# A change to a kernel

A Trainium2 kernel in Tile for eight cores. Each change is traced through the code before it is run; then its result is given, and at the end why.

## The inputs

From the reference program:

~~~python
kernel_name = 'mk_prb_d2_jaxref_r8_40acb0'
~~~

The reference program's inputs, by name, type and shape, before any split over the cores:

~~~text
L0_attn_x: bfloat16 [4, 512, 128]
L0_attn_W_disp: bfloat16 [128, 256]
L0_attn_W_val: bfloat16 [128, 128]
L0_attn_rel_pos_emb: bfloat16 [64, 16]
L0_attn_W_strain: bfloat16 [16, 16]
L0_attn_W_pos: bfloat16 [16, 16]
L0_attn_W_bond: bfloat16 [16, 1]
L0_attn_W_dmg: bfloat16 [16, 16]
L0_attn_b_dmg: bfloat16 [16]
L0_attn_W_dmg_out: bfloat16 [16, 1]
L0_attn_b_dmg_out: bfloat16 [1]
L0_attn_W_cproj: bfloat16 [128, 128]
L0_ffn_scale: bfloat16 [128]
L0_ffn_gate_w: bfloat16 [16, 128]
L0_ffn_gate_b: bfloat16 [16]
L0_ffn_mlp1_w: bfloat16 [16, 256, 128]
L0_ffn_mlp1_b: bfloat16 [16, 256]
L0_ffn_mlp2_w: bfloat16 [16, 128, 128]
L0_ffn_mlp2_b: bfloat16 [16, 128]
L1_attn_w_qkv: bfloat16 [128, 384]
L1_attn_w_out: bfloat16 [128, 128]
L1_ffn_rw1: bfloat16 [128, 512]
L1_ffn_rb1: bfloat16 [512]
L1_ffn_rw2: bfloat16 [512, 8]
L1_ffn_rb2: bfloat16 [8]
L1_ffn_W1: bfloat16 [8, 128, 512]
L1_ffn_b1: bfloat16 [8, 512]
L1_ffn_W2: bfloat16 [8, 512, 128]
L1_ffn_b2: bfloat16 [8, 128]
~~~

## The kernel

This version passes the check below. Parts that the changes do not touch are left out, as marked.

~~~python
from concourse import mybir
import concourse.bass as bass
from concourse.libnrt import PhysicalAddress, get_dma_mask_from_physical, logical_to_physical_core_id
AF = mybir.ActivationFunctionType
ALU = mybir.AluOpType
AX = mybir.AxisListType
ET = mybir.EngineType
BF = mybir.dt.bfloat16
F32 = mybir.dt.float32
I32 = mybir.dt.int32
PSUM = bass.MemoryType.PSUM
T = 512
W = 64
NH = 8
NEG = -1.0e30
EPS = 1e-5
DB = 16
VE = 72
SAFE_F2 = 32.0
def input_shard_spec():
    batch = ("core_a", "core_b")
    return {
        "L0_attn_x": (batch, None, None),
        "L0_attn_W_disp": (None, "hbm"),
        "L0_attn_W_val": (None, "hbm"),
        "L0_attn_W_cproj": ("hbm", None),
        "L0_ffn_mlp1_w": ("hbm", None, None),
        "L0_ffn_mlp1_b": ("hbm", None),
        "L0_ffn_mlp2_w": ("hbm", None, None),
        "L0_ffn_mlp2_b": ("hbm", None),
    }
def kernel(tc, ins, outs):
    nc = tc.nc
    with (
        tc.tile_pool(name="sb", bufs=1) as sb,
        tc.tile_pool(name="ps", bufs=1, space=PSUM) as ps,
    ):
        recv = [sb.tile([128, 2, 128] if g == 0 else [128, 1, 128], BF, name=f"recv{g}") for g in range(3)]
        gath = [sb.tile([128, 2, 4, 128], BF, name=f"gath{j}") for j in range(2)]
# ... lines 40 to 44 left out
def _peer(arm, rank):
    base = arm.logical - arm.logical % 8
    return PhysicalAddress.from_phys(logical_to_physical_core_id(base + rank, arm.node_id_4), node_id=arm.node_id_4)
def _send(cc, dst, src, sem, arm, rank):
    pa = _peer(arm, rank)
    mask = get_dma_mask_from_physical(arm.pa.phys, pa.phys)
    cc.remote_dma(dst, src, remote_sem=sem, pid=pa.pnc, routing_id=pa.rid, dma_engine_mask=mask)
    return bin(mask).count("1")
def _body(tc, nc, I, out, sb, ps, recv, gath, cc):
    half_v = nc.vector.partition_id() % 2
    half_s = nc.sync.partition_id() % 2
    valD = nc.dram_tensor("valD", [(W - 1) + T, VE], BF)
    rD = nc.dram_tensor("rD", [8, T], BF)
    x1D = nc.dram_tensor("x1D", [T, 128], F32)
    def t_(shape, dt, name, **kw):
        return sb.tile(shape, dt, name=name, **kw)
    def pm(dt=F32, n=512):
        return ps.tile([128, n], dt, name="pm", tag="pm", bufs=2)
    q0, q1 = nc.sync, nc.scalar
    x_sb = t_([128, 4, 128], BF, "x_sb")
    q0.dma_start(out=x_sb[:], in_=I("L0_attn_x")[0].rearrange("(k p) c -> p k c", p=128))
    wdisp = t_([128, 128], BF, "wdisp")
    q1.dma_start(out=wdisp[:], in_=I("L0_attn_W_disp")[:, :])
    wstr = t_([128, 16], BF, "wstr")
    q1.dma_start(out=wstr[:], in_=I("L0_attn_W_strain")[:, :].unsqueeze(0).to_broadcast([8, 16, 16]))
    wdmg = t_([128, 16], BF, "wdmg")
    q1.dma_start(out=wdmg[:], in_=I("L0_attn_W_dmg")[:, :].unsqueeze(0).to_broadcast([8, 16, 16]))
    vecs = t_([128, 3], BF, "vecs")
    q0.dma_start(out=vecs[:, 0:1], in_=I("L0_attn_W_bond")[:, :].unsqueeze(0).to_broadcast([8, 16, 1]))
    q0.dma_start(out=vecs[:, 1:2], in_=I("L0_attn_W_dmg_out")[:, :].unsqueeze(0).to_broadcast([8, 16, 1]))
    q0.dma_start(out=vecs[:, 2:3], in_=I("L0_attn_b_dmg")[:].unsqueeze(0).unsqueeze(2).to_broadcast([8, 16, 1]))
    wpos = t_([16, 8, 16], BF, "wpos")
    q0.dma_start(out=wpos[:], in_=I("L0_attn_W_pos")[:, :].unsqueeze(1).to_broadcast([16, 8, 16]))
    rel = t_([64, 16], BF, "rel")
    q0.dma_start(out=rel[:], in_=I("L0_attn_rel_pos_emb")[:, :])
    wval = t_([128, 64], BF, "wval")
    q0.dma_start(out=wval[:], in_=I("L0_attn_W_val")[:, :])
    bdo = t_([128, 1], BF, "bdo")
    q0.dma_start(out=bdo[:], in_=I("L0_attn_b_dmg_out")[:].unsqueeze(0).to_broadcast([128, 1]))
    gw = t_([16, 128], BF, "gw")
    q0.dma_start(out=gw[:], in_=I("L0_ffn_gate_w")[:, :])
    gb = t_([128, 16], BF, "gb")
    q0.dma_start(out=gb[:], in_=I("L0_ffn_gate_b")[:].unsqueeze(0).to_broadcast([128, 16]))
    fsc = t_([128, 1], BF, "fsc")
    q0.dma_start(out=fsc[:], in_=I("L0_ffn_scale")[:].unsqueeze(1))
    m1 = t_([128, 1024], BF, "m1")[:].rearrange("p (a b) -> p a b", a=8)
    q0.dma_start(out=m1, in_=I("L0_ffn_mlp1_w")[:, :, :].rearrange("e (i two) c -> i e two c", two=2)[:, :, 0, :])
    b1r = t_([8, 256], BF, "b1r")
    q0.dma_start(out=b1r[:], in_=I("L0_ffn_mlp1_b")[:, :])
    m2 = t_([128, 1024], BF, "m2")[:].rearrange("p (a b) -> p a b", a=8)
    q0.dma_start(out=m2, in_=I("L0_ffn_mlp2_w")[:, :, :].rearrange("e o i -> o e i"))
    b2r = t_([8, 128], BF, "b2r")
    q0.dma_start(out=b2r[:], in_=I("L0_ffn_mlp2_b")[:, :])
    wcp = t_([64, 128], BF, "wcp")
    q0.dma_start(out=wcp[:], in_=I("L0_attn_W_cproj")[:, :])
    wqkv = t_([128, 384], BF, "wqkv")
    q0.dma_start(out=wqkv[:], in_=I("L1_attn_w_qkv")[:, :])
    wout = t_([128, 128], BF, "wout")
    q0.dma_start(out=wout[:], in_=I("L1_attn_w_out")[:, :])
    rw1 = t_([128, 512], BF, "rw1")
    q0.dma_start(out=rw1[:], in_=I("L1_ffn_rw1")[:, :])
    rw2 = t_([128, 4, 8], BF, "rw2")
    q0.dma_start(out=rw2[:], in_=I("L1_ffn_rw2")[:, :].rearrange("(k p) e -> p k e", p=128))
    bias1 = t_([36, 128], BF, "bias1")
    q0.dma_start(out=bias1[0:32, :], in_=I("L1_ffn_b1")[:, :].rearrange("e (k f) -> (e k) f", f=128))
    q0.dma_start(out=bias1[32:36, :], in_=I("L1_ffn_rb1")[:].rearrange("(k f) -> k f", f=128))
    rb2 = t_([1, 8], BF, "rb2")
    q0.dma_start(out=rb2[:], in_=I("L1_ffn_rb2")[:].unsqueeze(0))
    fb1 = t_([8, 512], BF, "fb1")
    q0.dma_start(out=fb1[:], in_=I("L1_ffn_b1")[:, :])
    fb2 = t_([8, 128], BF, "fb2")
    q0.dma_start(out=fb2[:], in_=I("L1_ffn_b2")[:, :])
    ident = t_([128, 128], BF, "ident")
    mask8 = t_([128, 8], BF, "mask8")
    nhalf = t_([128, 4], F32, "nhalf")
    zer = t_([64, VE], BF, "zer")
    zrow = t_([1, 512], BF, "zrow")
    nident = t_([128, 128], BF, "nident")
    BDs = t_([128, 8, 16], BF, "BDs")
    BDd = t_([128, 8, 16], BF, "BDd")
    vec32 = t_([128, 3], F32, "vec32")
    wb = t_([128, 8], BF, "wb")
# ... lines 127 to 139 left out
    RT = t_([128, 64], F32, "RT")
# ... lines 141 to 143 left out
    with tc.manual_schedule(engines={ET.DVE, ET.Pool, ET.PE, ET.Activation}):
        nc.gpsimd.memset(ident[:], 1.0)
        nc.gpsimd.affine_select(out=ident[:], in_=ident[:], pattern=[[-1, 128]], compare_op=ALU.is_equal,
                                fill=0.0, base=0, channel_multiplier=1)
        nc.gpsimd.memset(mask8[:], 1.0)
        nc.gpsimd.affine_select(out=mask8[:], in_=mask8[:], pattern=[[-16, 8]], compare_op=ALU.is_ge,
                                fill=0.0, base=0, channel_multiplier=1)
        nc.gpsimd.affine_select(out=mask8[:], in_=mask8[:], pattern=[[16, 8]], compare_op=ALU.is_ge,
                                fill=0.0, base=15, channel_multiplier=-1)
        nc.vector.memset(nhalf[:], -0.5)
# ... lines 154 to 157 left out
        nc.vector.memset(Adb[:, 0:64], 0.0)
        nc.vector.tensor_scalar(nident[:], ident[:], -1.0, None, ALU.mult)
        pw = pm(BF, 128)
        nc.tensor.transpose(pw[:, 0:128], wdisp[:], ident[:])
        for k in range(4):
            nc.vector.bn_stats(st[:, k, :], x_sb[:, k, :])
# ... lines 164 to 184 left out
        pA = ps.tile([128, 2, T], F32, name="pA", tag="D", bufs=2)
# ... lines 186 to 204 left out
    q0.dma_start(out=valD[0:63, :], in_=zer[0:63, :])
    AR = t_([128, W, T], BF, "AR")
    def r_add(d):
        eng = nc.vector if d % 8 in (0, 3, 6) or d >= 60 else nc.gpsimd
        eng.tensor_scalar(AR[:, d, :], Ab[:, d + 1:d + 1 + T], RT[:, d:d + 1], 1.0, ALU.add, ALU.mult)
    def window(d, n_d, t, n_t):
        a = Adb[:]
        return bass.AP(tensor=a.tensor, offset=a.offset + t + 1 + d, ap=[list(a.ap[0]), [1, n_d], [1, n_t]])
    def stream(t0, nt, ds, nd, lb, ld, radd=False):
        half = nd // 2
        for d0 in ds:
# ... lines 216 to 218 left out
            G = g_[:].rearrange("p (d t) -> p d t", d=nd)
            for u in range(2):
                P_ = ps.tile([128, 1024], F32, name="P", tag="D", bufs=2)
                P = P_[:].rearrange("p (d t) -> p d t", d=half)
# ... lines 223 to 238 left out
            G = g_[:].rearrange("p (d t) -> p d t", d=nd)
# ... lines 240 to 250 left out
    last_gelu = [None]
    def seg_banks():
        return (ps.tile([128, 512], F32, name="lb", tag="lb"), ps.tile([128, 512], F32, name="ld", tag="ld"))
    def softhead(g, lb, ld, half=None, d0=0, d1=W):
        if g not in Dl:
            Dl[g] = t_([128, 1024], F32, "D", bufs=2)
        tz = t_([128, 512], F32, "tz", bufs=2)
        sl = slice(d0 * 8, d1 * 8)
        nc.scalar.activation(tz[:, sl], ld[:, sl], AF.Tanh, bias=hbo[:, 0:1], scale=0.5)
        if half is None:
            nc.vector.scalar_tensor_tensor(Dl[g][:, sl], tz[:, sl], -5.0, lb[:, sl], ALU.mult, ALU.add)
        else:
            o = Dl[g][:].rearrange("p (c x) -> p c x", c=2)[:, :, half * 256:(half + 1) * 256]
            nc.vector.scalar_tensor_tensor(o, tz[:].rearrange("p (c x) -> p c x", c=2), -5.0,
                                           lb[:].rearrange("p (c x) -> p c x", c=2), ALU.mult, ALU.add)
    mpart = {}
    def softmax_part(g, d0, d1):
        m = t_([128, 8], F32, f"mp{len(mpart)}")
        nc.vector.tensor_reduce(m[:], Dl[g][:, d0 * 8:d1 * 8].rearrange("p (d h) -> p h d", h=8), AX.X, ALU.max)
        mpart[len(mpart)] = m
    def soft_w(g):
        ks = ((0, 1), (2,), (3,))[g]
        n = len(ks)
        L = Dl[g][:, 0:512 * n].rearrange("p (c d h) -> p c d h", c=n, h=8)
# ... lines 275 to 286 left out
    def soft_pr(w3, k, q, nq):
        PR = t_([128, 32, VE], BF, "PR", bufs=2)
        for u in range(nq):
            n = 32 // nq
            us = slice(u * n, u * n + n)
            ds = slice(q * 32 + u * n, q * 32 + u * n + n)
            nc.vector.tensor_tensor(PR[:, us].rearrange("p d (e h) -> p d e h", e=9),
                                    vw[k][:, ds].rearrange("p d (e h) -> p d e h", e=9),
                                    w3[:, ds].unsqueeze(2).to_broadcast([128, n, 9, 8]), ALU.mult)
        return PR
    def soft_av(pav, PR, q, d0=0, d1=32):
        for d in range(d0, d1):
            nc.tensor.matmul(pav[:, 0:VE], ident[:], PR[:, d, :], start=(q == 0 and d == 0), stop=(q == 1 and d == 31))
    def soft_at(pav):
        ri = t_([128, 8], F32, "ri", bufs=2)
        nc.vector.reciprocal(ri[:], pav[:, 64:72])
        at = t_([128, 64], BF, "at0", bufs=2)
        nc.vector.tensor_tensor(at[:].rearrange("p (h e) -> p e h", h=8),
                                pav[:, 0:64].rearrange("p (e h) -> p e h", e=8),
                                ri[:].unsqueeze(1).to_broadcast([128, 8, 8]), ALU.mult)
        pat = pm(BF, 128)
        nc.tensor.transpose(pat[0:64, 0:128], at[:], ident[:])
        return pat
    def soft_atT(pat):
        atT = t_([64, 128], BF, "atT", bufs=2)
        nc.vector.tensor_copy(atT[:], pat[0:64, 0:128])
        pc = pm()
        nc.tensor.matmul(pc[:, 0:128], atT[:], wcp[:], start=True, stop=True)
        return pc
    def soft_part(pc, k):
        nc.vector.tensor_tensor(part[:, k, :], pc[:, 0:128], ffo[:, k, :], ALU.add)
        nc.gpsimd.tensor_tensor(xx[:, k, :], xx[:, k, :], part[:, k, :], ALU.add)
    def softrest(g):
        ks = ((0, 1), (2,), (3,))[g]
        for k, w3 in zip(ks, soft_w(g)):
            pav = pm()
            for q in range(2):
                soft_av(pav, soft_pr(w3, k, q, 2), q)
            soft_part(soft_atT(soft_at(pav)), k)
# ... lines 326 to 328 left out
    def pair_half(hf):
        lb, ld = seg_banks()
        b0 = (1 - hf) * 32
        def at_(bank):
            return lambda c, d: bank[:, c * 256 + (d - b0) * 8:c * 256 + (d - b0) * 8 + 8]
        stream(0, 256, (b0 + 24, b0 + 16, b0 + 8, b0), 8, at_(lb), at_(ld), radd=True)
        return lb, ld, 1 - hf
    def chunk_stream(k, ds, banks):
        lb, ld = banks
        stream(k * 128, 128, ds, 16, lambda c, d: lb[:, d * 8:d * 8 + 8], lambda c, d: ld[:, d * 8:d * 8 + 8])
# ... lines 339 to 346 left out
    q0.dma_start(out=valD[63:, :].rearrange("(k p) f -> p k f", p=128), in_=vsb[:])
# ... lines 348 to 351 left out
        q0.dma_start(out=v[:].rearrange("p a b -> p (a b)"), in_=src)
# ... lines 353 to 378 left out
    for k in range(4):
        nc.vector.max(mx[:, k, :], g[:, k, :])
    gm = t_([128, 4, 16], F32, "gm")
    nc.vector.tensor_tensor(gm[:], g[:], mx[:, :, 3:4].to_broadcast([128, 4, 16]), ALU.is_ge)
# ... lines 383 to 385 left out
    nc.scalar.activation(ge[:], gd[:], AF.Tanh, scale=-0.5)
    nc.vector.tensor_scalar(ge[:], ge[:], 1.0, None, ALU.add)
    gr = t_([128, 4, 16], F32, "gr")
    nc.vector.reciprocal(gr[:], ge[:])
    nc.vector.tensor_scalar(gr[:], gr[:], 2.0, -1.0, ALU.mult, ALU.add)
    nc.vector.tensor_tensor(gr[:], gr[:], gm[:], ALU.mult)
    gs = t_([128, 4], F32, "gs")
# ... lines 393 to 395 left out
    rt = t_([128, 4, 16], BF, "rt")
    nc.vector.tensor_tensor(rt[:], gr[:], gi[:].unsqueeze(2).to_broadcast([128, 4, 16]), ALU.mult)
    ro = t_([128, 4, 8], BF, "ro")
    nc.vector.tensor_copy(ro[:], rt[:, :, bass.ds(half_v * 8, 8)])
    prt = pm(BF, 512)
    for k in range(4):
        nc.tensor.transpose(prt[0:8, k * 128:(k + 1) * 128], ro[:, k, :], ident[:])
    rT = t_([8, T], BF, "rT")
    nc.vector.tensor_copy(rT[:], prt[0:8, :])
    q0.dma_start(out=rD[:, :], in_=rT[:])
    m1T = t_([128, 8, 128], BF, "m1T")
    m2T = t_([128, 8, 128], BF, "m2T")
    for src, dst, sc_ in ((m1, m1T, 1.0), (m2, m2T, 4.0)):
        for q in range(2):
            p_ = pm(BF, 512)
            for j in range(4):
                nc.tensor.transpose(p_[:, j * 128:(j + 1) * 128], src[:, q * 4 + j, :], ident[:])
            nc.vector.tensor_scalar(dst[:, q * 4:q * 4 + 4, :].rearrange("p a b -> p (a b)"), p_[:], sc_, None, ALU.mult)
    pb1 = pm(BF, 128)
    nc.tensor.transpose(pb1[:, 0:8], b1r[:].rearrange("e (i two) -> e two i", two=2)[:, 0, :], ident[0:8, 0:8])
    b1T = t_([128, 8], F32, "b1T")
    nc.vector.tensor_copy(b1T[:], pb1[:, 0:8])
    hrs, ths = [], []
    def ffn_half(q):
        rbc = t_([128, 4, T], BF, "rbc")
        q0.dma_start(out=rbc[:], in_=rD[q * 4:q * 4 + 4, :].unsqueeze(0).to_broadcast([128, 4, T]))
        hs = t_([128, 4, T], BF, "hs")
        for e in range(4):
            p_ = pm()
            nc.tensor.matmul(p_[:], m1T[:, q * 4 + e, :], tT[:], start=True, stop=True)
            nc.vector.tensor_scalar(hs[:, e, :], p_[:], b1T[:, q * 4 + e:q * 4 + e + 1], 7.0, ALU.add, ALU.min)
        hr_ = t_([128, 4, T], BF, "hrs", bufs=2)
        nc.vector.tensor_tensor(hr_[:], hs[:], rbc[:], ALU.mult)
        th = t_([128, 4, T], BF, "th", bufs=2)
        nc.scalar.activation(th[:], hs[:], AF.Tanh, scale=0.851)
        nc.vector.tensor_tensor(th[:], th[:], hr_[:], ALU.mult)
        hrs.append(hr_)
        ths.append(th)
    def ffn_y():
        acc = pm()
        nc.tensor.matmul(acc[:], zrow[:, 0:128], zrow[:], start=True, stop=False, skip_group_check=True)
        for k in range(4):
            sl = slice(k * 128, (k + 1) * 128)
            nc.tensor.matmul(acc[:, sl], rT[:, sl], b2r[:], start=False, stop=False, skip_group_check=True)
            for e in range(8):
                nc.tensor.matmul(acc[:, sl], hrs[e // 4][:, e % 4, sl], m2T[:, e, :], start=False, stop=False, skip_group_check=True)
                nc.tensor.matmul(acc[:, sl], ths[e // 4][:, e % 4, sl], m2T[:, e, :], start=False, stop=(e == 7 and k == 3), skip_group_check=True)
        nc.vector.tensor_copy(ffo[:], acc[:].rearrange("p (a b) -> p a b", a=4))
    ffn_half(0)
    softhead(0, *h0[:2], half=h0[2])
    def l1_consts():
        nc.gpsimd.memset(va[:, :, :, 8:9], 1.0)
        nc.gpsimd.memset(mask16[:], 1.0)
        nc.gpsimd.affine_select(out=mask16[:], in_=mask16[:], pattern=[[-8, 16]], compare_op=ALU.is_ge,
                                fill=0.0, base=0, channel_multiplier=1)
        nc.gpsimd.affine_select(out=mask16[:], in_=mask16[:], pattern=[[8, 16]], compare_op=ALU.is_ge,
                                fill=0.0, base=7, channel_multiplier=-1)
    mask16 = t_([128, 16], BF, "mask16")
    xo = t_([128, 256], BF, "xo")
    nbT = t_([128, 36], F32, "nbT")
    cE = t_([8, 2, 128], BF, "cE")
    cR = t_([1, 8], BF, "cR")
    one1 = t_([1, 128], BF, "one1")
    def moe_consts():
        pb = pm(BF, 128)
        nc.tensor.transpose(pb[:, 0:36], bias1[:], ident[0:36, 0:36])
        nc.vector.tensor_scalar(nbT[:], pb[:, 0:36], -1.0, None, ALU.mult)
        bsel = t_([128, 8, 4, 8], BF, "bsel")
        nc.gpsimd.memset(bsel[:], 0.0)
        bT = t_([128, 36], BF, "bT")
        nc.vector.tensor_copy(bT[:], pb[:, 0:36])
        for e in range(8):
            nc.gpsimd.tensor_copy(bsel[:, e, :, e], bT[:, e * 4:e * 4 + 4])
        pce = pm()
        for e in range(8):
            for f in range(4):
                nc.tensor.matmul(pce[:, 0:8], w2[e // 4][:, e % 4, f, :], bsel[:, e, f, :], start=(e == 0 and f == 0), stop=(e == 7 and f == 3))
        cET = t_([128, 16], BF, "cET")
        nc.vector.memset(cET[:], 0.0)
        nc.vector.tensor_copy(cET[:, 0:8], pce[:, 0:8])
        nc.vector.tensor_copy(cET[:, 8:16:2], pce[:, 0:8:2])
        for i in range(2):
            pct = pm(BF, 128)
            nc.tensor.transpose(pct[0:8, 0:128], cET[:, i * 8:i * 8 + 8], ident[:])
            nc.vector.tensor_tensor(cE[:, i, :], pct[0:8, 0:128], fb2[:], ALU.add)
        pcr = pm()
        for f in range(4):
            nc.tensor.matmul(pcr[0:1, 0:8], bT[:, 32 + f:33 + f], rw2[:, f, :], start=(f == 0), stop=(f == 3))
        nc.vector.tensor_tensor(cR[:], pcr[0:1, 0:8], rb2[:], ALU.add)
        nc.vector.memset(one1[:], 1.0)
    xT = {}
    def l1_x1(k):
        x1 = t_([128, 128], F32, "x1", bufs=2)
        nc.vector.tensor_tensor(x1[:], xx[:, k, :], recv[k // 2 + k // 3][:, k if k < 2 else 0, :], ALU.add)
        s_ = t_([128, 6], F32, "st1", bufs=2)
        m_ = t_([128, 2], F32, "mv1", bufs=2)
        nc.vector.bn_stats(s_[:], x1[:])
        nc.vector.bn_aggr(m_[:], s_[:])
        e_ = t_([128, 1], F32, "ep1", bufs=2)
        nc.vector.tensor_scalar(e_[:], m_[:, 1:2], EPS, None, ALU.add)
        r_ = t_([128, 1], F32, "rs1", bufs=2)
        nc.gpsimd.tensor_tensor(r_[:], e_[:], nhalf[:, 0:1], ALU.pow)
        q0.dma_start(out=x1D[k * 128:(k + 1) * 128, :], in_=x1[:])
        if k == 1:
            q0.dma_start(out=x1o[:, 0, :], in_=x1D[bass.ds(half_s * 128, 128), :])
        elif k > 1:
            q0.dma_start(out=x1o[(k - 2) * 64:(k - 1) * 64, 1, :],
                         in_=x1D[k * 128:(k + 1) * 128, :].rearrange("(p two) c -> two p c", two=2)[bass.ds(half_s, 1)])
        return x1, m_, r_
    def l1_xn(k, x1, m_, r_):
        x_ = t_([128, 128], BF, "xn1", bufs=2)
        nc.vector.tensor_scalar(x_[:], x1[:], m_[:, 0:1], r_[:], ALU.subtract, ALU.mult)
        pT = pm(BF, 128)
        nc.tensor.transpose(pT[:, 0:128], x_[:], ident[:])
        return pT
    def l1_xT(k, pT):
        if k == 0:
            xT[0] = t_([128, 2, 128], BF, "xT1", bufs=2)
        xt = xT[0][:, k, :] if k < 2 else t_([128, 2, 128], BF, "xT1", bufs=2)[:, 0, :]
        nc.vector.tensor_copy(xt, pT[:, 0:128])
        return xt
    def l1_k(k, xt):
        pk = pm()
        nc.tensor.matmul(pk[:, 0:128], wqkv[:, 128:256], xt, start=True, stop=True)
        nc.vector.tensor_copy(kT[:, k * 128:(k + 1) * 128], pk[:, 0:128])
    def l1_q(k, xt):
        n = 128 if k == 1 else 64
        o = 0 if k == 1 else k * 64
        own_x = (xT[0][:, bass.ds(half_v, 1), :] if k == 1 else
                 xt.rearrange("p (t two) -> p two t", two=2)[:, bass.ds(half_v, 1), :]).rearrange("p a c -> p (a c)")
        nc.vector.tensor_copy(xo[:, o:o + n], own_x)
        pq = pm()
        nc.tensor.matmul(pq[:, 0:n], wqkv[:, 0:128], xo[:, o:o + n], start=True, stop=True)
        qs = t_([128, 128], BF, "qs", bufs=2)
        nc.vector.tensor_copy(qs[:, 0:n], pq[:, 0:n])
        nc.gpsimd.tensor_tensor(qm["ABC"[k - 1]][:], qs[:, 0:n].unsqueeze(1).to_broadcast([128, 16, n]),
                                mask16[:].unsqueeze(2).to_broadcast([128, 16, n]), ALU.mult)
    def l1_v(k, xt):
        pv_ = pm()
        nc.tensor.matmul(pv_[:, 0:128], xt, wqkv[:, 256:384], start=True, stop=True)
        nc.vector.tensor_copy(va[:, k, :, 0:8], pv_[:, 0:128].rearrange("p (h d) -> p h d", h=16))
    def l1_in(k):
        xt = l1_xT(k, l1_xn(k, *l1_x1(k)))
        l1_k(k, xt)
        if k:
            l1_q(k, xt)
        l1_v(k, xt)
    N = {"A": 128, "B": 64, "C": 64}
    XS = {"A": slice(0, 128), "B": slice(128, 192), "C": slice(192, 256)}
    m2_ = t_([128, 4, 128], F32, "m2")
    res, x1o = m2_[:, 0:2, :], m2_[:, 2:4, :]
    gT = t_([8, 256], BF, "gT")
    gates = [t_([128, 8], F32, f"gate{j}") for j in range(2)]
    qm = {}
    def xs(tl):
        return xo[:, tl * 128:(tl + 1) * 128]
    def route_up(tl):
        ph = pm()
        for f in range(4):
            nc.tensor.matmul(ph[:, f * 128:(f + 1) * 128], rw1[:, f * 128:(f + 1) * 128], xs(tl), start=True, stop=True)
        hr = t_([128, 4, 128], BF, "he", bufs=4)
        nc.vector.tensor_tensor(hr[:], ph[:].rearrange("p (a b) -> p a b", a=4),
                                nbT[:, 32:36].unsqueeze(2).to_broadcast([128, 4, 128]), ALU.max)
        return hr
    def route_score(hr):
        psc = pm()
        nc.tensor.matmul(psc[:, 0:8], one1[:], cR[:], start=True, stop=False)
        for f in range(4):
            nc.tensor.matmul(psc[:, 0:8], hr[:, f, :], rw2[:, f, :], start=False, stop=(f == 3))
        sc = t_([128, 8], F32, "sc", bufs=2)
        mx_ = t_([128, 8], F32, "mx1", bufs=2)
        zc = t_([128, 8], F32, "zc", bufs=2)
        nc.vector.tensor_copy(sc[:], psc[:, 0:8])
        nc.vector.max(mx_[:], sc[:])
        nc.vector.tensor_scalar(zc[:], sc[:], mx_[:, 0:1], None, ALU.subtract)
        return sc, mx_, zc
    def route_exp(zc, tanh):
        ge_ = t_([128, 8], F32, "ge1", bufs=2)
        if tanh:
            nc.scalar.activation(ge_[:], zc[:], AF.Tanh, scale=-0.5)
            nc.vector.tensor_scalar(ge_[:], ge_[:], 1.0, None, ALU.add)
            nc.vector.reciprocal(ge_[:], ge_[:])
            nc.vector.tensor_scalar(ge_[:], ge_[:], 2.0, -1.0, ALU.mult, ALU.add)
        else:
            nc.scalar.activation(ge_[:], zc[:], AF.Exp)
        return ge_
    def route_gate(tl, sc, mx_, ge_):
        gk = t_([128, 8], F32, "gk", bufs=2)
        nc.vector.scalar_tensor_tensor(gk[:], sc[:], mx_[:, 1:2], ge_[:], ALU.is_ge, ALU.mult)
        gs_ = t_([128, 1], F32, "gs1", bufs=2)
        nc.vector.reduce_sum(gs_[:], gk[:], AX.X)
        nc.vector.reciprocal(gs_[:], gs_[:])
        nc.vector.tensor_scalar(gates[tl][:], gk[:], gs_[:], None, ALU.mult)
    def route_gT(tl):
        gbf = t_([128, 8], BF, "gbf", bufs=2)
        nc.vector.tensor_copy(gbf[:], gates[tl][:])
        pgT = pm(BF, 128)
        nc.tensor.transpose(pgT[0:8, 0:128], gbf[:], ident[:])
        nc.vector.tensor_copy(gT[:, tl * 128:(tl + 1) * 128], pgT[0:8, 0:128])
    def moe_up(tl, e, ph=None):
        act = tl == 1 and e % 2 == 1
        ph = ph or pm()
        for f in range(4):
            o = ph[:, f * 128:(f + 1) * 128]
            nc.tensor.matmul(o, w1[e // 4][:, e % 4, f * 128:(f + 1) * 128], xs(tl), start=True, stop=not act)
            if act:
                nc.tensor.matmul(o, fb1[:, f * 128:(f + 1) * 128], ident[0:8, e:e + 1].to_broadcast([8, 128]), start=False, stop=True)
        he = t_([128, 4, 128], BF, "he", bufs=4)
        if act:
            nc.scalar.activation(he[:], ph[:, 0:512].rearrange("p (a b) -> p a b", a=4), AF.Relu)
        else:
            nc.vector.tensor_tensor(he[:], ph[:, 0:512].rearrange("p (a b) -> p a b", a=4),
                                    nbT[:, e * 4:e * 4 + 4].unsqueeze(2).to_broadcast([128, 4, 128]), ALU.max)
        return he
    def moe_down(e, he, tail=True):
        py = ps.tile([128, 512], F32, name="py", tag="ld") if tail else pm()
        for f in range(4):
            nc.tensor.matmul(py[:, 0:128], he[:, f, :], w2[e // 4][:, e % 4, f, :], start=(f == 0), stop=(f == 3))
        return py
    def moe_gate(tl, e, py):
        nc.vector.scalar_tensor_tensor(res[:, tl, :], py[:, 0:128], gates[tl][:, e:e + 1],
                                       x1o[:, tl, :] if e == 0 else res[:, tl, :], ALU.mult, ALU.add)
    n_inc = [None]
    def exchange(g):
        k0 = (0, 2, 3)[g]
        src = part[:, k0:k0 + (2 if g == 0 else 1), :]
        for arm in tc.SwitchCoreId([ET.Pool], n=512):
            n_inc[0] = _send(cc, recv[g][:], src, cc.sems[g], arm, (arm.logical % 8) ^ 1)
        cc.wait_inc(cc.sems[g], n_inc[0], acquire=[recv[g][:]])
    flag = t_([1, 1], I32, "flag")
    def bound():
        bm = t_([128, 128], BF, "bm")
        nc.gpsimd.memset(bm[:], 1.0)
        nc.gpsimd.affine_select(out=bm[:].rearrange("p (a b) -> p a b", b=8), in_=bm[:].rearrange("p (a b) -> p a b", b=8),
                                pattern=[[-8, 16], [0, 8]], compare_op=ALU.is_ge, fill=0.0, base=0, channel_multiplier=1)
        nc.gpsimd.affine_select(out=bm[:].rearrange("p (a b) -> p a b", b=8), in_=bm[:].rearrange("p (a b) -> p a b", b=8),
                                pattern=[[8, 16], [0, 8]], compare_op=ALU.is_ge, fill=0.0, base=7, channel_multiplier=-1)
        pg_ = pm()
        nc.tensor.matmul(pg_[:, 0:128], wqkv[:, 0:128], wqkv[:, 0:128], start=True, stop=True)
        nc.tensor.matmul(pg_[:, 128:256], wqkv[:, 128:256], wqkv[:, 128:256], start=True, stop=True)
        gq_ = t_([128, 128], F32, "tn")
        nc.vector.tensor_tensor(gq_[:], pg_[:, 0:128], bm[:], ALU.mult)
        nc.vector.tensor_tensor(gq_[:], pg_[:, 128:256], gq_[:], ALU.mult)
        rsum = t_([128, 1], F32, "rsum")
        nc.vector.reduce_sum(rsum[:], gq_[:], AX.X)
        bm32 = t_([128, 128], F32, "bm32")
        nc.gpsimd.tensor_copy(bm32[:], bm[:])
        pF = pm()
        nc.tensor.matmul(pF[0:1, 0:128], rsum[:], bm32[:], start=True, stop=True)
        f2 = t_([1, 1], F32, "f2")
        nc.vector.tensor_reduce(f2[:], pF[0:1, 0:128], AX.X, ALU.max)
        fl = t_([1, 1], F32, "fl")
        nc.vector.tensor_scalar(fl[:], f2[:], SAFE_F2, None, ALU.is_lt)
        nc.vector.tensor_scalar(fl[:], fl[:], -1.0, 1.0, ALU.mult, ALU.add)
        nc.vector.tensor_copy(flag[:], fl[:])
    PT_ = []
    SC = 128.0 ** -0.5
    def s_tile():
        return ps.tile([128, 1024], F32, name="S", tag="D", bufs=2)
    def scores(kb, g, sub=None):
        n = N[g]
        nh = 1024 // n
        for h0_ in range(0, 16, nh):
            S = s_tile()
            for j in range(2):
                hs = slice(h0_ + j * nh // 2, h0_ + (j + 1) * nh // 2)
                o = S[:, j * 512:(j + 1) * 512]
                nc.tensor.matmul(o, kT[:, kb * 128:(kb + 1) * 128], qm[g][:, hs, :], start=True, stop=(sub is None))
                if sub is not None:
                    nc.tensor.matmul(o, sub[0], sub[1][:, hs, XS[g]], start=False, stop=True)
            nc.scalar.activation(PT_[0][:, h0_:h0_ + nh, kb, XS[g]], S[:].rearrange("p (h q) -> p h q", h=nh), AF.Exp, scale=SC)
    def zero_bank(t, n):
        nc.tensor.matmul(t[:, 0:n], zrow[:, 0:128], zrow[:, 0:n], start=True, stop=False, skip_group_check=True)
    def weighted(pO, tl, kbs):
        for kb in kbs:
            for h in range(16):
                nc.tensor.matmul(pO[:, tl * 256 + h * 9:tl * 256 + h * 9 + 9], PT_[0][:, h, kb, tl * 128:(tl + 1) * 128], va[:, kb, h, :],
                                 start=False, stop=False, skip_group_check=True)
    at = t_([128, 2, 128], BF, "at1")
    def normalise(tl, p):
        o = p[:, tl * 256:tl * 256 + 144].rearrange("p (h d) -> p h d", h=16)
        ri = t_([128, 16], F32, "ri1", bufs=2)
        nc.vector.reciprocal(ri[:], o[:, :, 8])
        nc.vector.tensor_tensor(at[:, tl, :].rearrange("p (h d) -> p h d", h=16), o[:, :, 0:8],
                                ri[:].unsqueeze(2).to_broadcast([128, 16, 8]), ALU.mult)
    def with_true_max(mexp):
        mq = t_([128, 3, 16], BF, "mq")
        mT = t_([16, 256], BF, "mT")
        for i, g in enumerate("ABC"):
            n = N[g]
            for hp in range(8):
                S = s_tile()
                for j in range(2):
                    nc.tensor.matmul(S[0:n, j * 512:(j + 1) * 512], qm[g][:, hp * 2 + j, :], kT[:], start=True, stop=True)
                nc.vector.tensor_reduce(mq[0:n, i, hp * 2:hp * 2 + 2], S[0:n].rearrange("p (j k) -> p j k", j=2), AX.X, ALU.max)
            p_ = pm(BF, 128)
            nc.tensor.transpose(p_[0:16, 0:n], mq[0:n, i, :], ident[0:n, 0:n])
            nc.vector.tensor_copy(mT[:, XS[g]], p_[0:16, 0:n])
        nc.vector.tensor_tensor(mexp, mT[:].unsqueeze(1).to_broadcast([16, 16, 256]),
                                nident[0:16, 0:16].unsqueeze(2).to_broadcast([16, 16, 256]), ALU.mult)
        one16 = t_([16, 128], BF, "one16")
        nc.vector.memset(one16[:], 1.0)
        for kb in range(4):
            for g in "ABC":
                scores(kb, g, (one16[:], mexp))
    own = t_([128, 2, 128], BF, "own")
    def final(tl):
        pf = pm()
        p_ = pm(BF, 128)
        nc.tensor.transpose(p_[:, 0:128], at[:, tl, :], ident[:])
        aT = t_([128, 128], BF, "aT", bufs=2)
        nc.vector.tensor_copy(aT[:], p_[:, 0:128])
        nc.tensor.matmul(pf[:, 0:128], gT[:, tl * 128:(tl + 1) * 128], cE[:, tl, :], start=True, stop=False)
        nc.tensor.matmul(pf[:, 0:128], aT[:], wout[:], start=False, stop=True)
        nc.vector.tensor_tensor(own[:, tl, :], pf[:, 0:128], res[:, tl, :], ALU.add)
    def gather(tl):
        for arm in tc.SwitchCoreId([ET.Pool], n=512):
            r = arm.logical % 8
            _send(cc, gath[tl][:, r % 2, r // 2, :], own[:, tl, :], cc.sems[3 + tl], arm, 0)
            if r == 0:
                tot = 0
                for q in range(8):
                    tot += bin(get_dma_mask_from_physical(_peer(arm, q).phys, arm.pa.phys)).count("1")
                cc.wait_inc(cc.sems[3 + tl], tot, acquire=[gath[tl][:]])
    def store(tl):
        for hf in range(2):
            eng = nc.sync if hf == 0 or tl == 0 else nc.scalar
            if tl == 0:
                dst = out[:, hf * 128:(hf + 1) * 128, :].rearrange("b p c -> p b c")
            else:
                dst = out[:, 256:512, :].rearrange("b (p two) c -> two p b c", two=2)[hf]
            eng.dma_start(out=dst, in_=gath[tl][:, hf])
    def units(kb, g):
        nh = 1024 // N[g]
        return [(kb, g, h0_) for h0_ in range(0, 16, nh)]
    def score_mm(u):
        kb, g, h0_ = u
        nh = 1024 // N[g]
        S = s_tile()
        for j in range(2):
            nc.tensor.matmul(S[:, j * 512:(j + 1) * 512], kT[:, kb * 128:(kb + 1) * 128],
                             qm[g][:, h0_ + j * nh // 2:h0_ + (j + 1) * nh // 2, :], start=True, stop=True)
        return S
    def score_exp(u, S):
        kb, g, h0_ = u
        nh = 1024 // N[g]
        nc.scalar.activation(PT_[0][:, h0_:h0_ + nh, kb, XS[g]], S[:].rearrange("p (h q) -> p h q", h=nh), AF.Exp, scale=SC)
    SQ = []
    def score_fill(us, n=2):
        while us and len(SQ) < n:
            u = us.pop(0)
            SQ.append((u, score_mm(u)))
    def score_go(us, k=1):
        for _ in range(k):
            if SQ:
                score_exp(*SQ.pop(0))
                score_fill(us)
    nc.gpsimd.tensor_tensor(xx[:], x_sb[:], xn[:], ALU.add)
    h1 = pair_half(1)
    ffn_half(1)
    softhead(0, *h1[:2], half=h1[2])
    b2 = seg_banks()
    chunk_stream(2, (48, 32), b2)
    ffn_y()
    va = t_([128, 4, 16, 9], BF, "va")
    kT = t_([128, T], BF, "m1")
    qm["A"] = t_([128, 16, 128], BF, "hs")
    w1, w2 = [], []
    for q in range(2):
        w1.append(t_([128, 4, 512], BF, "hrs", bufs=2))
        q0.dma_start(out=w1[q][:], in_=I("L1_ffn_W1")[q * 4:q * 4 + 4, :, :].rearrange("e c f -> c e f"))
        w2.append(t_([128, 4, 4, 128], BF, "th", bufs=2))
        q0.dma_start(out=w2[q][:], in_=I("L1_ffn_W2")[q * 4:q * 4 + 4, :, :].rearrange("e (k f) o -> f e k o", f=128))
    softrest(0)
    l1_consts()
    chunk_stream(2, (16, 0), b2)
    softhead(1, *b2)
    exchange(0)
    b3 = seg_banks()
    chunk_stream(3, (48,), b3)
    l1_in(0)
    l1_in(1)
    softrest(1)
    chunk_stream(3, (32,), b3)
    moe_consts()
    bound()
    exchange(1)
    ALL = {ET.DVE, ET.Pool, ET.PE, ET.Activation}
    chunk_stream(3, (16,), b3)
    softhead(2, *b3, d0=16)
    softmax_part(2, 16, W)
    sc, mx_, zc = route_score(route_up(0))
    route_gate(0, sc, mx_, route_exp(zc, True))
    for e in range(2):
        moe_gate(0, e, moe_down(e, moe_up(0, e), False))
    chunk_stream(3, (0,), b3)
    AR2 = t_([128, 32768], BF, "AR")
    PT_.append(AR2[:, 0:16384].rearrange("p (h k q) -> p h k q", h=16, k=4))
    for i, g_ in enumerate("BC"):
        qm[g_] = AR2[:, 16384 + i * 1024:16384 + (i + 1) * 1024].rearrange("p (h q) -> p h q", h=16)
    mexp = AR2[0:16, 20480:24576].rearrange("p (h q) -> p h q", h=16)
    us = units(0, "A") + units(1, "A")
    with tc.issue_after(last_gelu[0].ins), tc.manual_schedule(engines=ALL):
        softhead(2, *b3, d1=16)
        softmax_part(2, 0, 16)
        score_fill(us)
        (w3,) = soft_w(2)
        ln2 = l1_x1(2)
        score_go(us)
        pav = pm()
        PR = soft_pr(w3, 3, 0, 2)
        soft_av(pav, PR, 0, 0, 16)
        pT = l1_xn(2, *ln2)
        soft_av(pav, PR, 0, 16, 32)
        score_go(us)
        PR = soft_pr(w3, 3, 1, 2)
        soft_av(pav, PR, 1, 0, 16)
        xt = l1_xT(2, pT)
        soft_av(pav, PR, 1, 16, 32)
        l1_k(2, xt)
        us += units(2, "A")
        score_go(us)
        pat = soft_at(pav)
        l1_q(2, xt)
        pc = soft_atT(pat)
        l1_v(2, xt)
        soft_part(pc, 3)
        score_go(us)
        pO = ps.tile([128, 512], F32, name="pO", tag="lb")
        zero_bank(pO, 512)
        he = moe_up(0, 2)
    exchange(2)
    us += units(0, "B") + units(1, "B") + units(2, "B")
    with tc.manual_schedule(engines=ALL):
        fr = nc.values_load(flag[0:1, 0:1], min_val=0, max_val=1)
        py = moe_down(2, he)
        score_go(us)
        he = moe_up(0, 3)
        moe_gate(0, 2, py)
        ln3 = l1_x1(3)
        py = moe_down(3, he)
        score_go(us)
        he = moe_up(0, 4)
        pT = l1_xn(3, *ln3)
        moe_gate(0, 3, py)
        score_go(us)
        xt = l1_xT(3, pT)
        py = moe_down(4, he)
        l1_k(3, xt)
        us += units(3, "A") + units(3, "B")
        score_go(us)
        l1_q(3, xt)
        moe_gate(0, 4, py)
        he = moe_up(0, 5)
        l1_v(3, xt)
        score_go(us)
        hr = route_up(1)
        py = moe_down(5, he)
        sc, mx_, zc = route_score(hr)
        us += units(0, "C") + units(1, "C") + units(2, "C") + units(3, "C")
        he = moe_up(0, 6)
        ge_ = route_exp(zc, False)
        moe_gate(0, 5, py)
        score_go(us)
        py = moe_down(6, he)
        route_gate(1, sc, mx_, ge_)
        he = moe_up(0, 7)
        score_go(us)
        moe_gate(0, 6, py)
        route_gT(0)
        py = moe_down(7, he)
        route_gT(1)
        weighted(pO, 0, (0, 1))
        score_go(us)
        hes = [moe_up(1, 0)]
        moe_gate(0, 7, py)
        weighted(pO, 0, (2,))
        hes.append(moe_up(1, 1))
        score_go(us)
        py = moe_down(0, hes.pop(0))
        hes.append(moe_up(1, 2))
        moe_gate(1, 0, py)
        score_go(us)
        py = moe_down(1, hes.pop(0))
        hes.append(moe_up(1, 3))
        moe_gate(1, 1, py)
        while SQ:
            score_go(us)
    with tc.If(fr > 0):
        zero_bank(pO, 512)
        with_true_max(mexp)
        weighted(pO, 0, (0, 1, 2))
    with tc.manual_schedule(engines=ALL):
        weighted(pO, 0, (3,))
        normalise(0, pO)
        py = moe_down(2, hes.pop(0))
        hes.append(moe_up(1, 4))
        moe_gate(1, 2, py)
        final(0)
        py = moe_down(3, hes.pop(0))
        hes.append(moe_up(1, 5))
        moe_gate(1, 3, py)
        py = moe_down(4, hes.pop(0))
        weighted(pO, 1, (0, 1))
        hes.append(moe_up(1, 6))
        moe_gate(1, 4, py)
        py = moe_down(5, hes.pop(0))
        weighted(pO, 1, (2, 3))
        hes.append(moe_up(1, 7))
        moe_gate(1, 5, py)
        normalise(1, pO)
        py = moe_down(6, hes.pop(0))
        moe_gate(1, 6, py)
        py = moe_down(7, hes.pop(0))
        moe_gate(1, 7, py)
        final(1)
    gather(0)
    store(0)
    gather(1)
    store(1)
~~~

## The check

Each version is built for the chip and then run in the instruction-level simulator with its race detector on. The run must end, and the outputs must be finite and agree with the reference within bounds. A version can fail by a data race, a semaphore race, a deadlock, NaN or inf, wrong values, a read of memory that it has not written, or a refusal by the build. The simulator fills memory that was never written with NaN and refuses most reads of bytes that still belong to an earlier tile. Tile gives a tile its slot at its first write; tiles of one tag take their slots in the order in which the code first writes them, while other ready work may be reordered; a deadlock over slots is found when the kernel is built.

## Change 1, to the kernel above

~~~diff
--- before.py
+++ after.py
@@ -110,8 +110,6 @@
     q0.dma_start(out=bias1[32:36, :], in_=I("L1_ffn_rb1")[:].rearrange("(k f) -> k f", f=128))
     rb2 = t_([1, 8], BF, "rb2")
     q0.dma_start(out=rb2[:], in_=I("L1_ffn_rb2")[:].unsqueeze(0))
-    fb1 = t_([8, 512], BF, "fb1")
-    q0.dma_start(out=fb1[:], in_=I("L1_ffn_b1")[:, :])
     fb2 = t_([8, 128], BF, "fb2")
     q0.dma_start(out=fb2[:], in_=I("L1_ffn_b2")[:, :])
     ident = t_([128, 128], BF, "ident")
@@ -425,10 +423,10 @@
             nc.tensor.matmul(p_[:], m1T[:, q * 4 + e, :], tT[:], start=True, stop=True)
             nc.vector.tensor_scalar(hs[:, e, :], p_[:], b1T[:, q * 4 + e:q * 4 + e + 1], 7.0, ALU.add, ALU.min)
         hr_ = t_([128, 4, T], BF, "hrs", bufs=2)
-        nc.vector.tensor_tensor(hr_[:], hs[:], rbc[:], ALU.mult)
+        nc.gpsimd.tensor_tensor(hr_[:], hs[:], rbc[:], ALU.mult)
         th = t_([128, 4, T], BF, "th", bufs=2)
         nc.scalar.activation(th[:], hs[:], AF.Tanh, scale=0.851)
-        nc.vector.tensor_tensor(th[:], th[:], hr_[:], ALU.mult)
+        nc.gpsimd.tensor_tensor(th[:], th[:], hr_[:], ALU.mult)
         hrs.append(hr_)
         ths.append(th)
     def ffn_y():
@@ -453,36 +451,34 @@
     mask16 = t_([128, 16], BF, "mask16")
     xo = t_([128, 256], BF, "xo")
     nbT = t_([128, 36], F32, "nbT")
-    cE = t_([8, 2, 128], BF, "cE")
+    cE = t_([8, 128], BF, "cE")
     cR = t_([1, 8], BF, "cR")
     one1 = t_([1, 128], BF, "one1")
+    bT = t_([128, 36], BF, "bT")
+    bsel = t_([128, 8, 4, 8], BF, "bsel")
     def moe_consts():
         pb = pm(BF, 128)
         nc.tensor.transpose(pb[:, 0:36], bias1[:], ident[0:36, 0:36])
         nc.vector.tensor_scalar(nbT[:], pb[:, 0:36], -1.0, None, ALU.mult)
-        bsel = t_([128, 8, 4, 8], BF, "bsel")
         nc.gpsimd.memset(bsel[:], 0.0)
-        bT = t_([128, 36], BF, "bT")
         nc.vector.tensor_copy(bT[:], pb[:, 0:36])
         for e in range(8):
             nc.gpsimd.tensor_copy(bsel[:, e, :, e], bT[:, e * 4:e * 4 + 4])
-        pce = pm()
-        for e in range(8):
-            for f in range(4):
-                nc.tensor.matmul(pce[:, 0:8], w2[e // 4][:, e % 4, f, :], bsel[:, e, f, :], start=(e == 0 and f == 0), stop=(e == 7 and f == 3))
-        cET = t_([128, 16], BF, "cET")
-        nc.vector.memset(cET[:], 0.0)
-        nc.vector.tensor_copy(cET[:, 0:8], pce[:, 0:8])
-        nc.vector.tensor_copy(cET[:, 8:16:2], pce[:, 0:8:2])
-        for i in range(2):
-            pct = pm(BF, 128)
-            nc.tensor.transpose(pct[0:8, 0:128], cET[:, i * 8:i * 8 + 8], ident[:])
-            nc.vector.tensor_tensor(cE[:, i, :], pct[0:8, 0:128], fb2[:], ALU.add)
         pcr = pm()
         for f in range(4):
             nc.tensor.matmul(pcr[0:1, 0:8], bT[:, 32 + f:33 + f], rw2[:, f, :], start=(f == 0), stop=(f == 3))
         nc.vector.tensor_tensor(cR[:], pcr[0:1, 0:8], rb2[:], ALU.add)
         nc.vector.memset(one1[:], 1.0)
+    def moe_bias():
+        pce = pm()
+        for e in range(8):
+            for f in range(4):
+                nc.tensor.matmul(pce[:, 0:8], w2[e // 4][:, e % 4, f, :], bsel[:, e, f, :], start=(e == 0 and f == 0), stop=(e == 7 and f == 3))
+        cET = t_([128, 8], BF, "cET")
+        nc.vector.tensor_copy(cET[:], pce[:, 0:8])
+        pct = pm(BF, 128)
+        nc.tensor.transpose(pct[0:8, 0:128], cET[:], ident[:])
+        nc.vector.tensor_tensor(cE[:], pct[0:8, 0:128], fb2[:], ALU.add)
     xT = {}
     def l1_x1(k):
         x1 = t_([128, 128], F32, "x1", bufs=2)
@@ -592,20 +588,13 @@
         pgT = pm(BF, 128)
         nc.tensor.transpose(pgT[0:8, 0:128], gbf[:], ident[:])
         nc.vector.tensor_copy(gT[:, tl * 128:(tl + 1) * 128], pgT[0:8, 0:128])
-    def moe_up(tl, e, ph=None):
-        act = tl == 1 and e % 2 == 1
-        ph = ph or pm()
+    def moe_up(tl, e):
+        ph = pm()
         for f in range(4):
-            o = ph[:, f * 128:(f + 1) * 128]
-            nc.tensor.matmul(o, w1[e // 4][:, e % 4, f * 128:(f + 1) * 128], xs(tl), start=True, stop=not act)
-            if act:
-                nc.tensor.matmul(o, fb1[:, f * 128:(f + 1) * 128], ident[0:8, e:e + 1].to_broadcast([8, 128]), start=False, stop=True)
+            nc.tensor.matmul(ph[:, f * 128:(f + 1) * 128], w1[e // 4][:, e % 4, f * 128:(f + 1) * 128], xs(tl), start=True, stop=True)
         he = t_([128, 4, 128], BF, "he", bufs=4)
-        if act:
-            nc.scalar.activation(he[:], ph[:, 0:512].rearrange("p (a b) -> p a b", a=4), AF.Relu)
-        else:
-            nc.vector.tensor_tensor(he[:], ph[:, 0:512].rearrange("p (a b) -> p a b", a=4),
-                                    nbT[:, e * 4:e * 4 + 4].unsqueeze(2).to_broadcast([128, 4, 128]), ALU.max)
+        nc.vector.tensor_tensor(he[:], ph[:].rearrange("p (a b) -> p a b", a=4),
+                                nbT[:, e * 4:e * 4 + 4].unsqueeze(2).to_broadcast([128, 4, 128]), ALU.max)
         return he
     def moe_down(e, he, tail=True):
         py = ps.tile([128, 512], F32, name="py", tag="ld") if tail else pm()
@@ -705,7 +694,7 @@
         nc.tensor.transpose(p_[:, 0:128], at[:, tl, :], ident[:])
         aT = t_([128, 128], BF, "aT", bufs=2)
         nc.vector.tensor_copy(aT[:], p_[:, 0:128])
-        nc.tensor.matmul(pf[:, 0:128], gT[:, tl * 128:(tl + 1) * 128], cE[:, tl, :], start=True, stop=False)
+        nc.tensor.matmul(pf[:, 0:128], gT[:, tl * 128:(tl + 1) * 128], cE[:], start=True, stop=False)
         nc.tensor.matmul(pf[:, 0:128], aT[:], wout[:], start=False, stop=True)
         nc.vector.tensor_tensor(own[:, tl, :], pf[:, 0:128], res[:, tl, :], ALU.add)
     def gather(tl):
@@ -745,11 +734,16 @@
         while us and len(SQ) < n:
             u = us.pop(0)
             SQ.append((u, score_mm(u)))
-    def score_go(us, k=1):
-        for _ in range(k):
-            if SQ:
-                score_exp(*SQ.pop(0))
-                score_fill(us)
+    def score_go(us):
+        score_fill(us)
+        if SQ:
+            score_exp(*SQ.pop(0))
+    HE, PY = {}, {}
+    def expert_step(j):
+        if j < 16:
+            HE[j] = moe_up(j // 8, j % 8)
+        if j - 1 in HE:
+            moe_gate((j - 1) // 8, (j - 1) % 8, moe_down((j - 1) % 8, HE.pop(j - 1)))
     nc.gpsimd.tensor_tensor(xx[:], x_sb[:], xn[:], ALU.add)
     h1 = pair_half(1)
     ffn_half(1)
@@ -768,7 +762,10 @@
         q0.dma_start(out=w2[q][:], in_=I("L1_ffn_W2")[q * 4:q * 4 + 4, :, :].rearrange("e (k f) o -> f e k o", f=128))
     softrest(0)
     l1_consts()
+    moe_consts()
+    bound()
     chunk_stream(2, (16, 0), b2)
+    moe_bias()
     softhead(1, *b2)
     exchange(0)
     b3 = seg_banks()
@@ -777,8 +774,6 @@
     l1_in(1)
     softrest(1)
     chunk_stream(3, (32,), b3)
-    moe_consts()
-    bound()
     exchange(1)
     ALL = {ET.DVE, ET.Pool, ET.PE, ET.Activation}
     chunk_stream(3, (16,), b3)
@@ -786,16 +781,17 @@
     softmax_part(2, 16, W)
     sc, mx_, zc = route_score(route_up(0))
     route_gate(0, sc, mx_, route_exp(zc, True))
-    for e in range(2):
+    NE = 2
+    for e in range(NE):
         moe_gate(0, e, moe_down(e, moe_up(0, e), False))
-    chunk_stream(3, (0,), b3)
-    AR2 = t_([128, 32768], BF, "AR")
-    PT_.append(AR2[:, 0:16384].rearrange("p (h k q) -> p h k q", h=16, k=4))
-    for i, g_ in enumerate("BC"):
-        qm[g_] = AR2[:, 16384 + i * 1024:16384 + (i + 1) * 1024].rearrange("p (h q) -> p h q", h=16)
-    mexp = AR2[0:16, 20480:24576].rearrange("p (h q) -> p h q", h=16)
-    us = units(0, "A") + units(1, "A")
-    with tc.issue_after(last_gelu[0].ins), tc.manual_schedule(engines=ALL):
+    with tc.manual_schedule(engines=ALL):
+        chunk_stream(3, (0,), b3)
+        AR2 = t_([128, 32768], BF, "AR")
+        PT_.append(AR2[:, 0:16384].rearrange("p (h k q) -> p h k q", h=16, k=4))
+        for i, g_ in enumerate("BC"):
+            qm[g_] = AR2[:, 16384 + i * 1024:16384 + (i + 1) * 1024].rearrange("p (h q) -> p h q", h=16)
+        mexp = AR2[0:16, 20480:24576].rearrange("p (h q) -> p h q", h=16)
+        us = units(0, "A") + units(1, "A")
         softhead(2, *b3, d1=16)
         softmax_part(2, 0, 16)
         score_fill(us)
@@ -819,67 +815,50 @@
         l1_q(2, xt)
         pc = soft_atT(pat)
         l1_v(2, xt)
+        score_go(us)
         soft_part(pc, 3)
-        score_go(us)
         pO = ps.tile([128, 512], F32, name="pO", tag="lb")
         zero_bank(pO, 512)
-        he = moe_up(0, 2)
+        expert_step(NE)
     exchange(2)
     us += units(0, "B") + units(1, "B") + units(2, "B")
     with tc.manual_schedule(engines=ALL):
         fr = nc.values_load(flag[0:1, 0:1], min_val=0, max_val=1)
-        py = moe_down(2, he)
-        score_go(us)
-        he = moe_up(0, 3)
-        moe_gate(0, 2, py)
+        score_go(us)
+        expert_step(NE + 1)
         ln3 = l1_x1(3)
-        py = moe_down(3, he)
-        score_go(us)
-        he = moe_up(0, 4)
+        score_go(us)
+        expert_step(NE + 2)
         pT = l1_xn(3, *ln3)
-        moe_gate(0, 3, py)
         score_go(us)
         xt = l1_xT(3, pT)
-        py = moe_down(4, he)
         l1_k(3, xt)
         us += units(3, "A") + units(3, "B")
-        score_go(us)
         l1_q(3, xt)
-        moe_gate(0, 4, py)
-        he = moe_up(0, 5)
+        score_go(us)
+        hr = route_up(1)
         l1_v(3, xt)
         score_go(us)
-        hr = route_up(1)
-        py = moe_down(5, he)
+        expert_step(NE + 3)
+        us += units(0, "C") + units(1, "C") + units(2, "C") + units(3, "C")
         sc, mx_, zc = route_score(hr)
-        us += units(0, "C") + units(1, "C") + units(2, "C") + units(3, "C")
-        he = moe_up(0, 6)
         ge_ = route_exp(zc, False)
-        moe_gate(0, 5, py)
-        score_go(us)
-        py = moe_down(6, he)
+        score_go(us)
+        weighted(pO, 0, (0, 1))
+        expert_step(NE + 4)
         route_gate(1, sc, mx_, ge_)
-        he = moe_up(0, 7)
-        score_go(us)
-        moe_gate(0, 6, py)
+        score_go(us)
+        weighted(pO, 0, (2,))
+        expert_step(NE + 5)
         route_gT(0)
-        py = moe_down(7, he)
+        score_go(us)
+        expert_step(NE + 6)
         route_gT(1)
-        weighted(pO, 0, (0, 1))
-        score_go(us)
-        hes = [moe_up(1, 0)]
-        moe_gate(0, 7, py)
-        weighted(pO, 0, (2,))
-        hes.append(moe_up(1, 1))
-        score_go(us)
-        py = moe_down(0, hes.pop(0))
-        hes.append(moe_up(1, 2))
-        moe_gate(1, 0, py)
-        score_go(us)
-        py = moe_down(1, hes.pop(0))
-        hes.append(moe_up(1, 3))
-        moe_gate(1, 1, py)
-        while SQ:
+        score_go(us)
+        j = NE + 7
+        while SQ or us:
+            expert_step(j)
+            j += 1
             score_go(us)
     with tc.If(fr > 0):
         zero_bank(pO, 512)
@@ -887,27 +866,22 @@
         weighted(pO, 0, (0, 1, 2))
     with tc.manual_schedule(engines=ALL):
         weighted(pO, 0, (3,))
+        expert_step(j)
         normalise(0, pO)
-        py = moe_down(2, hes.pop(0))
-        hes.append(moe_up(1, 4))
-        moe_gate(1, 2, py)
+        weighted(pO, 1, (0,))
+        expert_step(j + 1)
         final(0)
-        py = moe_down(3, hes.pop(0))
-        hes.append(moe_up(1, 5))
-        moe_gate(1, 3, py)
-        py = moe_down(4, hes.pop(0))
-        weighted(pO, 1, (0, 1))
-        hes.append(moe_up(1, 6))
-        moe_gate(1, 4, py)
-        py = moe_down(5, hes.pop(0))
-        weighted(pO, 1, (2, 3))
-        hes.append(moe_up(1, 7))
-        moe_gate(1, 5, py)
+        weighted(pO, 1, (1,))
+        j += 2
+        for kb in (2, 3):
+            expert_step(j)
+            weighted(pO, 1, (kb,))
+            j += 1
+        while j < 16:
+            expert_step(j)
+            j += 1
         normalise(1, pO)
-        py = moe_down(6, hes.pop(0))
-        moe_gate(1, 6, py)
-        py = moe_down(7, hes.pop(0))
-        moe_gate(1, 7, py)
+        expert_step(16)
         final(1)
     gather(0)
     store(0)
~~~

### Trace

1. The diff, in order.
   - `fb1` and its DMA are removed.
   - Two multiplies in `ffn_half` move to `nc.gpsimd`.
   - `cE` becomes `[8, 128]`. `bT` and `bsel` are made outside `moe_consts`, and the `pce`/`cET`/`cE` part becomes `moe_bias`.
   - `moe_up` loses its `act` path and its `ph` argument, and `final` reads `cE[:]`.
   - `score_go` fills before it exponentiates. `expert_step` with the dict `HE` is new.
   - `moe_consts()` and `bound()` move ahead of `chunk_stream(2, (16, 0), b2)`, and `moe_bias()` follows it.
   - `chunk_stream(3, (0,), b3)` and `AR2` enter the manual block, and `tc.issue_after` goes.
   - Blocks two and three are rewritten with `expert_step`. Tags touched: `D`, `pm`, `ld`, `lb`, `he`.

2. Removed names. Is `fb1` or the `act` path still used? The printed users were both inside `moe_up`. The remaining calls are `moe_up(0, e)` and `moe_up(j // 8, j % 8)`, without `ph`. `he` and `hes` have no printed reader left. Closed for the printed lines.

3. Pool multiplies. `hr_ = hs * rbc` and `th = th * hr_` are bf16 SBUF operands of equal shape. The Trainium skill bars Pool from PSUM, and none of these tiles is in PSUM. It also warns that consecutive Pool instructions are no barrier between cores. Here each instruction reads the partitions it writes, so each core sees its own 16 partitions, and Tile tracks the ACT write of `th`. Legal.

4. Arithmetic of the bias. `max(ph, -b1)` equals `relu(ph + b1) - b1`, so each expert lacks `W2 · b1`. The old `cE[:, 1]` kept that term for even experts only, since odd ones used `Relu` with `fb1`. Now all 16 expert passes take the `max` path, and `cE` holds `pce` for all eight plus `fb2`. `gT` is `[8, 128]` per half and `cE[:]` is `[8, 128]`, so contraction 8 gives `[128, 128]`. Values agree.

5. Moved constants. Who writes what `moe_consts` reads? `bias1`, `rw2`, `rb2` and `ident` come from early DMAs and the first block. `bsel` is zeroed, then filled from `bT` on Pool with the same partitions. `moe_bias` reads `w2[0..1]`, whose DMAs are written before `softrest(0)`. Their slots (tag `th`, two) wait for the `ths` readers in `ffn_y`, also earlier in code. `cE` is first read in `final(0)`, far later. No cycle: nothing in `ffn_y` waits on `moe_bias`.

6. `bound()` earlier. It reads `wqkv` only, plus its own tiles. `gq_` has tag `tn`; other holders of that tag are not printed, so nothing is said about them. `flag` is written before `values_load`. Its Pool work now precedes `exchange(0)`, which adds no wait on a peer.

7. `pm` slots (two) in manual block one. Order: `pav`, `pT`, `pk`, `pat`, `pq`, `pc`, `pv`, then `ph` of `expert_step(2)`. Can `ph` wait on a later release? It takes the slot of `pc` or `pv`; `soft_part(pc, 3)` and the `va` copy are written before it, and the moved `score_go` uses only tag `D`. `pat` takes the slot of `pav` or `pk`: its predecessors are read by `soft_at`'s vector ops and the `kT` copy, both earlier. Closed. In block two `pT` from `l1_xn(3)` stays live over one `score_go` only; `route_up(1)`, `l1_v(3)`, step 5 and `route_score` each drain their tile at once.

8. Score queue. Could an exp or matmul run before its inputs? `us` starts with 4 units; `score_fill` takes two. Block one has four calls. Call 1 finds the queue full and pops `(0,A,0)`; call 2 fills a third S, whose slot was freed by the exp of call 1. After call 4 all four units of key blocks 0 and 1 for A are exponentiated, one unit is queued and one is left in `us`. Block two adds 3 B units, making 4. `qm["B"]` came from `l1_q(2)`. Calls 1 to 3 leave one; then `units(3, "A")` and `units(3, "B")` are added after `l1_k(3)`, and call 4 pops `(2, "B")` for matmul. C units are added after `l1_q(3)`, which writes `qm["C"]`. Every fill follows its writers, and no third S waits on a later exp.

9. Does `weighted` read unwritten `PT_`? `weighted(pO, 0, (0, 1))` follows ten exps, and the first four suffice. `(2,)` needs exps 5 and 6, also done. Total units are 8 + 4 + 4 = 16. After the ninth call of block two, 13 are done, one is queued and two remain. The loop runs three trips at j = 9, 10, 11 and ends with j = 12, both lists empty. All PT columns for four key blocks are written before `weighted(pO, 0, (3,))` and `weighted(pO, 1, ...)`.

10. Expert loop. Step 2: up(0,2); 1 is not in `HE`. Steps 3 to 8 gate experts 2 to 7 of half 0. Step 8 issues `moe_up(1, 0)` after `l1_q(3)` wrote `xo[:, 192:256]`. Step 9 gates (1,0), after `route_gate(1, ...)` and the `x1o[:, 1, :]` DMAs. After the If: 12, 13, 14, 15, then `expert_step(16)` gates (1,7). The inner `while j < 16` has no trips, since j is 16. `final(0)` follows step 8's gate of (0,7), `final(1)` follows step 16. Every expert is gated once.

11. Tags `he` (four) and `ld` (one). Live at most: `HE[4]`, `hr`, `HE[5]`, three. `py` first appears at step 3, after `softhead(2, *b3, d1=16)` read `ld`; each later `py` waits for the previous `moe_gate`, already issued. `pO` takes `lb` after the same softhead. Across the If only `HE[11]` is live, with its `ph` drained.

12. `pO` bank. `normalise(0, pO)` on VectorE is followed by PE writes to the same bank in `weighted(pO, 1, (0,))`. The Trainium skill makes that a collision if simultaneous; Tile orders any two engines on one bank within a tensor. `zero_bank` set the written bits of all 512 columns with its start, and no later start touches the bank outside the If.

13. `AR2` and the manual stream. AR's printed reader is `stream`, whose body is partly left out; in code all of it precedes the first `PT_` write, so the slot is freed by earlier instructions. The P tiles of tag `D` likewise precede the first S. The removed `issue_after` only ordered work that the fixed order now places after the stream. The inner lines of `stream` under fixed order cannot be checked.

14. Space: `fb1` goes, `cE` and `cET` shrink, `bT` and `bsel` keep their sizes. No growth.

15. Weighing: no fault was followed to a failure. The riskiest new access is `weighted(pO, 0, (2,))` and the later reads of `PT_` under the reordered `score_go`; the 16-unit count with `while SQ or us:` closes it. Residual doubt sits in the unseen `stream` body under the manual order. The forecast is a pass.

Verdict before the run: it passes the check (chance of passing: 86 in 100).

### Result

The version passed the check.

## Why change 1 passed

A near version produced NaN or inf:

~~~text
concourse.bass_interp.WorkerFailure: Worker process crashed during simulation: 1 (exit code 1), 2 (exit code 1), 3 (exit code 1), 4 (exit code 1), 5 (exit code 1), 6 (exit code 1), 7 (exit code 1), 8 (exit code 1)
Worker 1 raised bass_rust.NonfiniteError: pm_4250 has 16384 nan elements, 100%
(The other workers' errors are in this exception's `raised`, and on stderr.)
~~~

From that version to this one:

~~~diff
--- before.py
+++ after.py
@@ -878,11 +878,9 @@
             weighted(pO, 1, (kb,))
             j += 1
-        while j < 17:
+        while j < 16:
             expert_step(j)
-            if j == 15:
-                normalise(1, pO)
             j += 1
-        if j > 17:
-            normalise(1, pO)
+        normalise(1, pO)
+        expert_step(16)
         final(1)
     gather(0)
~~~

The place most easily broken is the tail of the expert pipeline, where `j` is computed by loops and, in the near version, decides whether `normalise(1, pO)` runs. `final(1)` transposes `at[:, tl, :]`, and only `normalise` writes that half.

Recount: 16 score units; 4 exps in block one and 9 in block two before the loop leave three, so `while SQ or us:` takes `j` from 9 to 12. After the If, `expert_step` runs for 12, 13, 14 and 15, leaving `j` at 16.

In the near version `while j < 17:` then makes one trip with `j` 16: `if j == 15:` is false, `j` becomes 17, and `if j > 17:` is false too. `normalise(1, pO)` never runs, so `at[:, 1, :]` is unwritten and NaN-filled. The message reports `pm_4250` with 16384 NaN elements, 100%. That equals 128 by 128, the shape of `p_ = pm(BF, 128)` in `final`, so it is likely that transpose's output; the message does not name it.

The passing version calls `normalise(1, pO)` unconditionally, after `weighted(pO, 1, (kb,))` for 2 and 3, then `expert_step(16)` and `final(1)`. The deciding rule is the check's: memory never written holds NaN. The rest follows from the code.

On a chip. No chip run of this version is shown, and a pass in the simulator leaves that open.

The trace in hindsight. The forecast was right. Steps 8 to 10 decided it: their counts, 13 exps after the ninth call of block two, three trips, `j` 12 and then 16, recount correctly. Step 10 saw that the inner loop has no trips, but no step checked that `at[:, 1, :]` is written before `final(1)`; step 15 named the `PT_` reads as riskiest instead.

Step 13 is false in "AR's printed reader is `stream`": no printed line of `stream` reads `AR`; the printed access is the write in `r_add`. That step, including what `issue_after` ordered, rested on left-out lines. The pass settles its doubt about the fixed order in the simulator, and step 6's about tag `tn`.

To carry over. When a rewrite lets a computed loop index decide where a one-off call sits, run the index to its final value and confirm that the call that fills each buffer half is reached before that half's reader.
